# A change to a kernel

A Trainium2 kernel in raw Bass. Each change is traced through the code before it is run; then its result is given, and at the end why.

## The inputs

From the reference program:

~~~python
kernel_name = 'mk_xattn_seq_d2_seqx_r4_999e5a'
~~~

The reference program's inputs, by name, type and shape:

~~~text
x: float32 [1, 2048, 256]
ctx_768: float32 [1, 1601, 192]
L0_xattn_W_proj: float32 [192, 256]
L0_xattn_b_proj: float32 [256]
L0_xattn_g_state: float32 [256]
L0_xattn_beta_state: float32 [256]
L0_xattn_g_input: float32 [256]
L0_xattn_beta_input: float32 [256]
L0_xattn_g_out: float32 [256]
L0_xattn_beta_out: float32 [256]
L0_xattn_W_u: float32 [512, 256]
L0_xattn_b_u: float32 [256]
L0_xattn_W_r: float32 [512, 256]
L0_xattn_b_r: float32 [256]
L0_xattn_W_n: float32 [512, 256]
L0_xattn_b_n: float32 [256]
L1_xattn_ln1_g: float32 [256]
L1_xattn_ln1_b: float32 [256]
L1_xattn_ln2_g: float32 [256]
L1_xattn_ln2_b: float32 [256]
L1_xattn_ln3_g: float32 [256]
L1_xattn_ln3_b: float32 [256]
L1_xattn_sa_wq: float32 [256, 256]
L1_xattn_sa_bq: float32 [256]
L1_xattn_sa_wk: float32 [256, 256]
L1_xattn_sa_bk: float32 [256]
L1_xattn_sa_wv: float32 [256, 256]
L1_xattn_sa_bv: float32 [256]
L1_xattn_sa_wo: float32 [256, 256]
L1_xattn_sa_bo: float32 [256]
L1_xattn_ca_wq: float32 [256, 256]
L1_xattn_ca_bq: float32 [256]
L1_xattn_ca_wk: float32 [256, 192]
L1_xattn_ca_bk: float32 [256]
L1_xattn_ca_wv: float32 [256, 192]
L1_xattn_ca_bv: float32 [256]
L1_xattn_ca_wo: float32 [256, 256]
L1_xattn_ca_bo: float32 [256]
L1_xattn_mlp_w1: float32 [1024, 256]
L1_xattn_mlp_b1: float32 [1024]
L1_xattn_mlp_w2: float32 [256, 1024]
L1_xattn_mlp_b2: float32 [256]
~~~

## The kernel

This version passes the check below. Parts that the changes do not touch are left out, as marked.

~~~python
from contextlib import ExitStack
import numpy as np
import concourse.bass as bass
from concourse import mybir
F32 = mybir.dt.float32
F32R = mybir.dt.float32r
I32 = mybir.dt.int32
ALU = mybir.AluOpType
ACT = mybir.ActivationFunctionType
AX = mybir.AxisListType.X
P = 128
T = 2048
# ... lines 13 to 16 left out
CHUNK = 512
CHUNKS = T // CHUNK
TPC = CHUNK // P
LT = -(-L // P)
LLAST = L - (LT - 1) * P
HEADS, HD = 16, 16
GROUPS = 4
GH = HEADS // GROUPS
GP = GROUPS // 2
HID = 4 * D
SCALE = HD ** -0.5
# ... lines 28 to 30 left out
ROWS = 3 * HD
# ... lines 32 to 45 left out
BOUND = 32.0 / SCALE
AMGM = 64.0
COLS = ["L0_xattn_g_state", "L0_xattn_beta_state", "L0_xattn_g_input",
        "L0_xattn_beta_input", "L0_xattn_b_r", "L1_xattn_ln1_g", "L1_xattn_ln1_b",
        "L1_xattn_ln2_g", "L1_xattn_ln2_b", "L1_xattn_ln3_g", "L1_xattn_ln3_b",
        "L1_xattn_sa_bq", "L1_xattn_sa_bk", "L1_xattn_ca_bq", "L1_xattn_ca_bk",
        "L1_xattn_mlp_b1"]
ROWS0 = ["L0_xattn_b_u", "L0_xattn_b_n", "L0_xattn_g_out", "L0_xattn_beta_out"]
ROWS1 = ["L1_xattn_sa_bv", "L1_xattn_sa_bo", "L1_xattn_ca_bo", "L1_xattn_mlp_b2"]
NCOL = 2 * (len(COLS) - 1) + HID // P
# ... lines 56 to 66 stand in the diff
LOOK = 3
FLAG_STEP, FLAG_LOAD = 59, 61
END = CHUNK // 2
END_TILES = TPC // 2
END_HIDDEN = (0, 1, 6, 7)
END_TURN = 4
END_OUT = (2, 3, 4, 5)
END_EARLY = 6
class Map:
    def __init__(self, nc, start, end):
        self.nc, self.at, self.end = nc, start, end
    def region(self, nbytes):
        off = self.at
        self.at += -(-nbytes // 32) * 32
        assert self.at <= self.end, (self.at, self.end)
        return off
    def put(self, name, shape, dt, off):
        return self.nc.alloc_sbuf_tensor_at(name, shape, dt, offset=off)
    def new(self, name, shape, dt):
        return self.put(name, shape, dt, self.region(int(np.prod(shape[1:])) * 4))
# ... lines 87 to 93 left out
def wait(eng, s, value):
    if not isinstance(value, int) or value > 0:
        eng.wait_ge(s, value)
def pieces(keys):
    return [(n, min(CHUNK, keys - n)) for n in range(0, keys, CHUNK)]
def program(nc, d, out):
    ctx = ExitStack()
    with ctx:
        build(nc, ctx, d, out)
def build(nc, ctx, d, out):
    def sem(name):
        return ctx.enter_context(nc.semaphore(name))
    m = Map(nc, -(-nc.sbuf_base // 32) * 32, nc.sbuf_usable_end)
    ident = m.new("ident", [P, P], F32)
# ... lines 108 to 114 stand in the diff
    small = m.new("small", [P, 288], F32)
    flag = m.new("flag", [1, 3], I32)
    oKST = m.region(HP * T * 4)
    oV = m.region(TILES * HEADS * 32 * 4)
    oQST = m.region(HP * CHUNK * 4)
    oP = m.region(4 * 2 * CHUNK * 4)
    oON = m.region(GROUPS * CHUNK * 4 + 2 * CHUNK * 4)
    oREC = m.region(CHUNK * 4)
    oWOP = m.region(GROUPS * D * 4)
    oXH = m.region(TPC * D * 4 + 2 * CHUNK * 4)
    Rp = m.new("Rp", [HEADS, NPART, CHUNK], F32)
# ... lines 126 to 132 left out
    ONF = m.put("ONF", [P, GP, CHUNK], F32, oON)
    SUMS = m.put("SUMS", [P, CHUNK], F32, oON + GP * CHUNK * 4)
    OT = m.put("OT", [P, 2, CHUNK], F32, oON + GROUPS * CHUNK * 4)
    REC = m.put("REC", [P, CHUNK], F32, oREC)
    WOP = m.put("WOP", [P, GP, D], F32, oWOP)
    XH = m.put("XH", [P, TPC, D], F32, oXH)
    HC = m.put("HC", [P, 2, CHUNK], F32, oXH + TPC * D * 4)
    W1 = m.put("W1", [P, 2, HID], F32, oW1)
    W2 = m.put("W2", [P, HID // P, D], F32, oKST + -(-HP * LPAD * 4 // 32) * 32)
    oHOLE = oKST + -(-HP * LPAD * 4 // 32) * 32 + HID // P * D * 4
    assert oHOLE + HID * 4 <= oV
    W1H = [m.put("W1H0", [P, HID], F32, oHOLE), m.put("W1H1", [P, HID], F32, oV + LT * HEADS * 32 * 4)]
    assert (TILES - LT) * HEADS * 32 * 4 >= HID * 4 and GP * D * 4 + CHUNK * 4 <= GROUPS * D * 4
# ... lines 146 to 153 stand in the diff
    PARTS = s.new("PARTS", [P, 2, NPART, CHUNK], F32)
    R = s.new("R", [HEADS, CHUNK], F32)
    oCAWQ = s.region(2 * D * 4)
    CAWQ = m.put("CAWQ", [P, 2, D], F32, oCAWQ)
    CAWQL = m.put("CAWQL", [P, 2, D], F32, oCAWQ)
    CAWQH = m.put("CAWQH", [P, 2, D], F32, oON + GP * CHUNK * 4 + CHUNK * 4)
    assert GP * CHUNK * 4 + CHUNK * 4 + 2 * D * 4 <= GROUPS * CHUNK * 4
    NQ = m.put("NQ", [P, CHUNK], F32, oQST + 7 * CHUNK * 4)
    KPARTS = m.put("KPARTS", [P, 2, NPART, CHUNK], F32, oW1)
    PX2 = m.put("PX2", [P, 2, 2, CHUNK], F32, oW1)
# ... lines 164 to 168 left out
    ctxT = s.new("ctxT", [P, 2, LPAD], F32)
    WQ = s.new("WQ", [P, 2, D], F32)
    s = Map(nc, oKST + 2 * T * 4, oV)
    CHI = s.new("CHI", [P, 2, LPAD], F32)
    CLO = s.new("CLO", [P, 2, LPAD], F32)
    CN = s.new("CN", [P, LT, 2 * CW], F32)
    WN = s.new("WN", [P, 2, D + 1], F32)
# ... lines 176 to 184 left out
    CF = s.new("CF", [P, 2, 4, P], F32)
    XT = s.new("XT", [P, 2, CHUNK], F32)
    RPS = s.new("RPS", [P, 2, P], F32)
    TR = s.new("TR", [P, 2, P], F32)
    rows0 = s.new("rows0", [P, len(ROWS0), D], F32)
    W0 = m.put("W0", [P, 3, 4, D], F32, oON)
    CN32 = m.put("CN32", [P, LT, CW], F32, oON)
    XH1 = m.put("XH1", [P, 2, D], F32, oXH + 6 * D * 4)
    XHS = m.put("XHS", [P, 2, 2, D], F32, oXH + 8 * D * 4)
    UZ = m.put("UZ", [P, D], F32, oREC)
    CZ = m.put("CZ", [P, D], F32, oREC + D * 4)
# ... lines 196 to 201 left out
    CF4 = s.new("CF4", [P, TPC, 4, P], F32)
    XHS4 = s.new("XHS4", [P, TPC, 2, D], F32)
    TR4 = s.new("TR4", [P, TPC, 2, P], F32)
    RPS4 = s.new("RPS4", [P, TPC, 2, P], F32)
    TU4 = s.new("TU4", [P, TPC, D], F32)
    CD4 = s.new("CD4", [P, TPC, D], F32)
    E4 = s.new("E4", [P, TPC, D], F32)
# ... lines 209 to 224 left out
    PS = ctx.enter_context(nc.psum_tensor("PS", [P, 8, CHUNK], F32))
# ... lines 226 to 231 left out
    def col(name, c=0):
        i = 2 * COLS.index(name) + c
        return cols[:, i:i + 1]
# ... lines 235 to 257 left out
    per = """scores exp pv heads paired decided sums sums_taken normed y y_taken hat hT hc hc_lo unit unit_taken gelu mlp
        mlp_taken out_ready flag_row flag wop""".split()
    only_cross = ("gelu", "mlp", "mlp_taken", "out_ready", "decided")
    A = [{n: sem(f"{('self', 'cross')[a]}_{n}") for n in per if a or n not in only_cross} for a in range(2)]
# ... lines 262 to 266 left out
    s_vst = [sem(f"v_cross_loaded{g}") for g in range(GP)]
# ... lines 268 to 295 left out
    for n in range(CHUNKS):
# ... lines 297 to 299 left out
        stage3.append([(10 * n + i,) + e for i, e in enumerate(ks + vs[:2] + norms[:1] + qs + vs[2:] + norms[1:])])
    counts = {"squares": 6 * CHUNKS - 4 * CHUNKS, "v_unit_taken": 0, "norms_taken": CHUNKS}
    for e in sum(stage3, []):
        name = {"v": "v_unit_taken", "norm": "norms_taken"}.get(e[1], "squares")
        counts[name] += 1
        taken3.append((S[name], counts[name]))
        done3.append((done3[-1] if done3 else 0) + (e[1] != "norm"))
# ... lines 307 to 334 left out
        n = i if i < CHUNKS else CHUNKS + (i - CHUNKS) // 2 if i < 3 * CHUNKS else i - CHUNKS
        return PARTS[:, mm], S[f"parts_stored{mm}"], n
    def v_parts(n, kr):
        return V[0:kr, n, :, :].rearrange("p (b r) (q e) -> p b (r q) e", r=2, e=HD)
    def wait_parts_stored(eng, n, kind=""):
        for mm in range(2):
            eng.wait_ge(S[f"{kind}parts_stored{mm}"], 16 * n)
    def events(a, first, c):
        NK = NKS[a]
        ev = {t: [] for t in range(GROUPS * NK)}
# ... lines 345 to 353 stand in the diff
                divide_unit(a, g * NK, g)
            elif a == 1:
                divide_unit(0, 0, 0)
        if a == 1 or not first:
            for kind, at in rest.items():
                n = PARTS_OF[kind]
                for j, t in enumerate(at):
                    ev[t].append((o, kind, j // n, j % n, j % n == n - 1))
            ev[HAT_STEP[a]].append((o, "hat", 0, 0, True))
        else:
            for kind, at in FIRST_REST.items():
                for t in at:
                    ev[t].append((0, kind, 0, 0, True))
        if a == 0 and c == CHUNKS - 1:
            ev[FLAG_STEP].append((0, "flag", 0, 0, True))
        return ev
# ... lines 370 to 373 left out
    def _(sp):
# ... lines 375 to 391 left out
        for half in range(2):
            sp.dma_start(CAKV[half * HALF:(half + 1) * HALF, 0, 1], d["cak"][P:CTX, :]).then_inc(S["cols_loaded"], 16)
        sp.dma_start(cols[:], d["cols"]).then_inc(S["cols_loaded"], 16)
# ... lines 395 to 399 left out
        sp.dma_start(spread[:], d["spread"]).then_inc(S["const_loaded"], 16)
# ... lines 401 to 420 left out
        def load_keys(g, cols_, s_to):
            for b, part in enumerate(KBLOCK):
                rows = kd[0][part, g * GH * HD:(g + 1) * GH * HD, cols_] \
                    .rearrange("(j two d) n -> two d j n", two=2, d=HD)
                for odd in range(2):
                    at_ = odd * HALF + b * HD
                    sp.dma_start(KST[0][at_:at_ + HD, 2 * g:2 * g + 2, cols_], rows[odd]).then_inc(s_to, 16)
        def load_key_quarter(n):
            wait_parts_stored(sp, n + 1, "k_")
            load_keys(0, slice(n * CHUNK, (n + 1) * CHUNK), s_kst[0][n])
        for b in range(2, CHUNKS):
            sp.wait_ge(S["l0_q"], 2 * b)
            load_xt(b)
        sp.wait_ge(S["l0_routed"], TILES)
        sp.wait_ge(S["rows1_loaded"], 16 * (len(ROWS1) + 1))
# ... lines 436 to 441 stand in the diff
                pair = 2 * (g if place is None else place)
                for b, part in enumerate(QBLOCK):
                    rows = qd[a][part, g * GH * HD:(g + 1) * GH * HD, bass.ds(c * CHUNK, CHUNK)] \
                        .rearrange("(j two d) n -> two d j n", two=2, d=HD)
                    for odd in range(2):
                        at_ = odd * HALF + b * HD
                        sp.dma_start(QST[at_:at_ + HD, pair:pair + 2, :], rows[odd]).then_inc(s_to, 16)
            def load_shift(c, g, s_to):
                rows = sd[a][:, g * GH:(g + 1) * GH, bass.ds(c * CHUNK, CHUNK)] \
                    .rearrange("r (j two) n -> two r j n", two=2)
# ... lines 452 to 454 left out
            def load_values(g, last):
                sp.wait_ge(A[0]["pv"], last)
# ... lines 457 to 469 left out
                    load_ones(range(2 * g, 2 * g + 2), s_kst[0][CHUNKS + g - 1])
                    load_keys(g, slice(0, T), s_kst[0][CHUNKS + g - 1])
                sp.wait_ge(S["shift_stored"], 16 * CHUNKS)
                for g in range(2, GROUPS):
                    load_q(0, g, s_qst[0][g])
                    load_shift(0, g, s_qst[0][g])
            else:
                wait_parts_stored(sp, 2 * CHUNKS + 1)
                sp.wait_ge(S["shift_stored"], 16 * (CHUNKS + 1))
                sp.wait_ge(S["v_cross_stored"], 16)
# ... lines 480 to 485 stand in the diff
                        rows = kd[1][part, g * GH * HD:(g + 1) * GH * HD, :] \
                            .rearrange("(j two d) n -> two d j n", two=2, d=HD)
                        for odd in range(2):
                            at_ = odd * HALF + b * HD
                            sp.dma_start(KST[1][at_:at_ + HD, 2 * g:2 * g + 2, 0:L], rows[odd]) \
                                .then_inc(s_kst[1][g], 16)
                    load_q(0, g, s_qst[1][g])
                    load_shift(0, g, s_qst[1][g])
                    if g == 1:
                        load_values(g, last)
            def general(f):
                _, c0, n = DECIDES[f]
                sp.wait_ge(A[a]["flag"], decision(f)[2])
                bounded = sp.value_load(flag[0:1, f:f + 1], min_val=0, max_val=1)
                def load_staged_keys(g):
                    for b, part in enumerate(KBLOCK):
                        rows = kd[a][part, g * GH * HD:(g + 1) * GH * HD, :] \
                            .rearrange("(j two d) n -> two d j n", two=2, d=HD)
                        for odd in range(2):
                            at_ = odd * HALF + b * HD
                            sp.dma_start(KST[a][at_:at_ + HD, 0:2, 0:KEYS[a]], rows[odd]).then_inc(G[f]["q"], 16)
# ... lines 507 to 514 left out
                with sp.If(bounded < 1):
# ... lines 516 to 520 left out
                    if f == 2:
                        sp.wait_ge(A[a]["scores"], 2 * steps)
# ... lines 523 to 525 left out
                            sp.wait_ge(s_qst[a][g], 16 * QSLOADS)
                        with sp.Fori(0, n) as c:
                            one(c)
                    sp.wait_ge(G[f]["stored"], 16 * n)
                    load_staged_keys(0)
                    if f < 2:
                        for g in range(GROUPS):
                            load_q(0, g, G[f]["q"])
                            load_shift(0, g, G[f]["q"])
            general(a)
            if a == 0:
# ... lines 537 to 546 stand in the diff
            for c in range(1, CHUNKS):
                for g in range(GROUPS):
# ... lines 549 to 554 stand in the diff
        sp.wait_ge(S["end_stored"], 16 * TPC)
    @block.gpsimd
    def _(gp):
        gp.memset(ctxT[:, :, L:LPAD], 0.0).then_inc(S["pads_cleared"], 1)
        gp.wait_ge(S["pads_cleared"], 1)
        gp.memset(ONES[SUM:SUM + 1, :], 1.0).then_inc(S["pads_cleared"], 1)
        gp.wait_ge(S["pads_cleared"], 2)
        gp.memset(CAKV[HALF:P, 1, 1, :], 0.0).then_inc(S["pads_cleared"], 1)
        gp.wait_ge(S["pads_cleared"], 3)
        gp.memset(V[:], 1.0).then_inc(S["v_cleared"], 1)
        def store_parts(u, dst, n, w, mm, place=None):
            buffer, stored, _ = part_buffer(u if place is None else place)
# ... lines 567 to 581 left out
        gp.tensor_scalar(W0[:, 2, 0:2, :], W0[:, 2, 0:2, :], 0.5, None, ALU.mult).then_inc(S["w0_halved"], 1)
# ... lines 583 to 599 left out
        with gp.Fori(0, CHUNKS - 1) as c:
            for tt in range(TPC):
                gp.wait_ge(A[1]["out_ready"], c * TPC + tt + 1)
# ... lines 603 to 607 left out
    def _(act):
# ... lines 609 to 682 left out
        def routed_out(b):
            act.wait_ge(S["l0_pv"], LT * (b + 1))
            wait(act, S["l0_routed"], TPC * b)
            act.copy(OC[:, 0, :], PS[:, 4, :])
            act.copy(OC[0:SUM + 1, 1, :], PS[0:SUM + 1, 5, :]).then_inc(S["l0_oc"], 1)
# ... lines 688 to 700 left out
        def state_hat(i):
            if i is None:
# ... lines 703 to 758 left out
        def slot(k):
# ... lines 760 to 771 left out
            if g is not None:
# ... lines 773 to 776 left out
            if g is not None:
                update(g)
            if j == 0:
                piece(n + 3)
                if g is not None:
# ... lines 782 to 784 left out
                if r is not None:
                    concat(r)
            else:
# ... lines 788 to 791 left out
                if r is not None:
                    concat(r)
                if g is not None:
                    candidate(g)
            if h is not None:
# ... lines 797 to 802 left out
        for a in range(2):
            NK, at = NKS[a], A[a]
# ... lines 805 to 811 left out
            def chunk(c, first):
                for t in range(steps):
                    kr = key_rows(a, t % NK)
                    for half in range(2):
                        h = (c * steps + t) * 2 + half
                        act.wait_ge(at["scores"], h + 1)
                        if half == 0:
                            wait(act, at["pv"], c * steps + t + 1 - PLACES[a] // 2)
                            if a == 1 and first and t < 2:
                                act.wait_ge(A[0]["pv"], HALVES // 2 - 2 + 2 * t)
# ... lines 822 to 855 left out
    def _(pe):
# ... lines 857 to 911 left out
        for kind, n in START:
# ... lines 913 to 1071 left out
        def slot(k):
# ... lines 1073 to 1075 left out
            if j == 0:
# ... lines 1077 to 1083 left out
                if g is not None:
# ... lines 1085 to 1089 left out
                if r is not None:
                    route(r)
                l0_scores(n + 3)
                if g is not None:
                    candidate(g)
                l0_pv(n + 1)
                if r is not None:
                    hats(r)
                if h is not None:
# ... lines 1099 to 1101 left out
            def maxima(i):
                if i < len(ms):
                    max_piece(ms[i])
                elif ms and i == 4:
# ... lines 1106 to 1109 left out
            if r is not None:
# ... lines 1111 to 1115 left out
            if g is not None:
# ... lines 1117 to 1121 left out
            if r is not None:
                hats(r)
            if g is not None:
                candidate(g)
            if h is not None:
# ... lines 1127 to 1138 left out
        for a in range(2):
            NK, at = NKS[a], A[a]
            steps = GROUPS * NK
            def decide(f):
                row_ready = decision(f)[0]
                pe.wait_ge(A[DECIDES[f][0]]["flag_row"], row_ready)
                pe.matmul(PS[0:1, 7, 0:HEADS], sm(TB + f, 1, HEADS), ident[0:HEADS, 0:HEADS], start=True,
                          stop=True).then_inc(A[DECIDES[f][0]]["flag_row"], 1)
# ... lines 1147 to 1149 left out
            def load_flag(f):
                pe.wait_ge(A[DECIDES[f][0]]["flag"], decision(f)[2])
                return pe.value_load(flag[0:1, f:f + 1], min_val=0, max_val=1)
            def general(f, bounded):
# ... lines 1154 to 1173 left out
                with pe.If(bounded < 1):
                    if f == 1:
                        pe.wait_ge(A[0]["exp"], HALVES)
# ... lines 1177 to 1195 left out
            def scores(c, n, first, a=a, at=at, NK=NK, steps=steps):
# ... lines 1197 to 1210 left out
                if a == 1 and first and n < LOOK:
                    pe.wait_ge(A[0]["exp"], HALVES - 2 + n)
# ... lines 1213 to 1219 left out
            def pv(c, t, a=a, at=at, NK=NK, steps=steps):
# ... lines 1221 to 1225 left out
                if kt == 0:
                    wait(pe, at["heads"], c * GROUPS + g)
                    if a == 1 and c == 0 and g == 0:
                        pe.wait_ge(A[0]["heads"], CHUNKS * GROUPS)
                for j in range(GH):
                    ins = pe.matmul(PS[32 * j:32 * j + 32, 6, :], V[0:kr, kt, 2 * (g // 2 * GH + j) + g % 2, :],
                                    exp_place(a, 2 * (c * steps + t) + j // 2)[0:kr, j % 2, :],
                                    start=(kt == 0), stop=(kt == NK - 1))
                ins.then_inc(at["pv"], 1)
            def bank7_taken(c, kind, i, at=at):
                q = c - 1
# ... lines 1237 to 1243 stand in the diff
                             "flag": (A[1]["flag"], decision(2 if c == CHUNKS else 1)[2])}[kind]
# ... lines 1245 to 1256 stand in the diff
                    hi, lo = CAWQH[:, c, w].bitcast(F32R), CAWQL[:, c, w].bitcast(F32R)
                else:
                    hi, lo = W1H[c][:, w].bitcast(F32R), W1L[:, c, w].bitcast(F32R)
                h_hi, h_lo = HCH[c][:, span].bitcast(F32R), HCL[:, c, span].bitcast(F32R)
                pe.matmul(out_, hi, h_hi, start=(c == 0), stop=False)
                pe.matmul(out_, lo, h_hi, start=False, stop=False)
                return pe.matmul(out_, hi, h_lo, start=False, stop=(c == 1))
            def piece(kind, i, q, part, at=at):
                first, last = part == 0, part == PARTS_OF[kind] - 1
                def share(n):
                    w = n // PARTS_OF[kind]
                    return range(part * w, (part + 1) * w)
                if kind == "y":
                    if i == 0 and first:
                        pe.wait_ge(at["normed"], (q + 1) * GP)
                        pe.wait_ge(at["wop"], 16)
                    for g in share(GP):
                        ins = pe.matmul(PS[:, 7, 0:D], ONF[:, g, i * P:(i + 1) * P], WOP[:, g, :],
                                        start=(g == 0), stop=(g == GP - 1))
                    if last:
                        ins.then_inc(at["y"], 1)
                if kind == "h":
                    pe.wait_ge(at["hat"], q + 1)
# ... lines 1280 to 1302 left out
            def chunk(c, first):
                ev = events(a, first, c)
# ... lines 1305 to 1307 left out
                for t in range(steps):
# ... lines 1309 to 1311 left out
                        loaded = load_flag(2)
                    if t == 0:
                        if a == 1 and first:
                            self_pv(CHUNKS - 1, GROUPS * NKS[0] - 1)
                        if not first:
                            pv(c - 1, steps - 1)
                        scores(c, 1, first)
                        scores(c, 2, first)
                    else:
                        if 2 * t + 2 < 2 * steps:
# ... lines 1322 to 1336 stand in the diff
                    if 2 * t + 3 < 2 * steps:
                        scores(c, 2 * t + 3, first)
                return loaded
            bounded = chunk(0, True)
            if a == 1:
                general(2, bounded)
                pe.wait_ge(S["w1_split"], 2)
                pe.wait_ge(S["w2_loaded"], 16)
            for c in range(1, CHUNKS):
                bounded = chunk(c, False)
# ... lines 1347 to 1350 left out
            sums(CHUNKS, 0)
            q = CHUNKS - 1
            units = HID // P
            def end_projection(g, i):
                return pe.matmul(PS[:, i, 0:D], ONF[:, g, i * P:(i + 1) * P], WOP[:, g, :],
                                 start=(g == 0), stop=(g == GP - 1))
            def end_turn(half):
                pe.wait_ge(at["hat"], q + 1 + half)
# ... lines 1359 to 1374 left out
            pe.wait_ge(at["normed"], CHUNKS * GP - 1)
            for i in range(TPC):
                end_projection(0, i)
            for half in range(2):
                pe.wait_ge(at["normed"], CHUNKS * GP + half)
# ... lines 1380 to 1395 left out
    def _(ve):
        ch = Chain(ve, S["dve_chain"])
        def rsqrt(n, link, i=0, ag=None, y=None, tmp=None):
            y = sm(NY + i, n) if y is None else y
            v, a_, b_, bits = (sm(o, n) for o in tmp or (NVAR, NA, NB, NI))
            ag = AG + 2 * i if ag is None else ag
            var = sm(ag, 2 * n).rearrange("p (n two) -> p n two", two=2)[:, :, 1:2].rearrange("p n o -> p (n o)")
            link(ve.tensor_scalar(v, var, EPS, None, ALU.add))
            link(ve.tensor_scalar(bits.bitcast(I32), v.bitcast(I32), 1, None, ALU.logical_shift_right))
            link(ve.tensor_scalar(y.bitcast(I32), bits.bitcast(I32), -1.0, float(0x5f3759df),
                                  ALU.mult, ALU.add))
            for _ in range(3):
                link(ve.tensor_tensor(a_, y, y, ALU.mult))
                link(ve.scalar_tensor_tensor(out=b_, in0=a_, scalar=-0.5, in1=v, op0=ALU.mult, op1=ALU.mult))
                link(ve.scalar_tensor_tensor(out=y, in0=b_, scalar=1.5, in1=y, op0=ALU.add, op1=ALU.mult))
# ... lines 1411 to 1415 left out
        def two(dst, src, link):
            link(ve.tensor_copy(dst[0].bitcast(F32R), src))
            return ve.tensor_tensor(dst[1].bitcast(F32R), src, dst[0], ALU.subtract)
        def parts(i, w, mm):
            u = 2 * i + mm
            hi, lo = (PARTS[:, mm, r, 0:w] for r in range(NPART))
            ve.tensor_tensor(SQ[:, mm, 0:w].bitcast(F32R), lo, lo, ALU.mult).then_inc(S["squares"], 1)
            ve.wait_ge(S["squares"], u + 1)
            ch(ve.tensor_copy(hi.bitcast(F32R), lo))
            ve.tensor_tensor(lo.bitcast(F32R), lo, hi, ALU.subtract).then_inc(S["parts_ready"], 1)
            ve.wait_ge(S["parts_ready"], u + 1)
        def lower_parts(u, w, mm):
            ve.wait_ge(S["squares"], u + 1)
            hi, lo = (part_buffer(u)[0][:, r, 0:w] for r in range(NPART))
            ve.tensor_tensor(lo.bitcast(F32R), lo, hi, ALU.subtract).then_inc(S["parts_ready"], 1)
            ve.wait_ge(S["parts_ready"], u + 1)
        def k_norm(i, a, n, w, bank=6):
# ... lines 1433 to 1436 left out
            if n == CHUNKS - 1:
                ch(ve.tensor_reduce(sm(KMT + a, 1, HEADS), sm(KM + 4 * a, 4, HEADS), AX, ALU.max))
                ch(ve.tensor_scalar(sm(NCF + a, 1, HEADS), sm(KMT + a, 1, HEADS), -1.0 / (2 * AMGM), None,
                                    ALU.mult))
# ... lines 1441 to 1444 left out
        def q_norm(i, n, bank):
            ve.wait_ge(S["norms"], i + 1)
            ch(ve.tensor_scalar(R[:], PS[0:HEADS, bank, :], sm(NCF + 1, 1, HEADS), -AMGM / 2,
                                ALU.mult, ALU.add))
# ... lines 1449 to 1454 left out
        def q_lo(b, mm):
            ve.wait_ge(S["l0_q_hi"], 2 * b + mm + 1)
            bank, q = q_bank(b, mm), QP[b % 2]
            if mm == 0:
                ins = ve.tensor_tensor(q[:, 1, :].bitcast(F32R), PS[:, bank, :], q[:, 0, :], ALU.subtract)
            else:
                ins = ve.tensor_tensor(q[HALF:P, 2, :].bitcast(F32R), PS[HALF:P, bank, :], q[HALF:P, 2, :],
                                       ALU.subtract)
# ... lines 1463 to 1472 left out
        for kind, n in START:
# ... lines 1474 to 1483 left out
            ve.tensor_tensor(v_features(n, kr), PS[0:kr, n % 4, 0:D].rearrange("p (b r e) -> p b r e", r=2, e=HD),
                             CABV[0:kr].rearrange("p (b r e) -> p b r e", r=2, e=HD),
                             ALU.add).then_inc(S["ctx_taken_dve"], 1)
        negmax(0)
        ve.wait_ge(S["ctx_hi"], len(CTX_PARTS))
        ve.tensor_tensor(CLO[:, 0, :].bitcast(F32R), ctxT[:, 0, :], CHI[:, 0, :], ALU.subtract)
        ve.tensor_tensor(CLO[0:SUM, 1, :].bitcast(F32R), ctxT[0:SUM, 1, :], CHI[0:SUM, 1, :], ALU.subtract) \
            .then_inc(S["ctx_lo"], 1)
        ve.wait_ge(S["ctx_hi"], len(CTX_PARTS) + 1)
        ve.tensor_tensor(CN[:, 0:LT - 1, CW:2 * CW].bitcast(F32R), CN32[:, 0:LT - 1, :],
                         CN[:, 0:LT - 1, 0:CW], ALU.subtract)
        ve.tensor_tensor(CN[0:LLAST, LT - 1, CW:2 * CW].bitcast(F32R), CN32[0:LLAST, LT - 1, :],
# ... lines 1496 to 1502 stand in the diff
                         ALU.subtract).then_inc(S["ctx_lo"], 1)
        def context_keys(n):
            for e in CONTEXT_KEYS.get(n, ()):
                i = e[1]
                if e[0] == "norm":
                    k_norm(i, 1, i, pcs[i][1], context_bank(e))
                else:
                    lower_parts(CK + i, pcs[i // 2][1], i % 2)
        def x_stats(tiles):
            if tiles.start == 0:
# ... lines 1513 to 1523 left out
            ve.scalar_tensor_tensor(out=sm(NMX, TILES), in0=mean, scalar=-1.0, in1=sm(NYX, TILES),
                                    op0=ALU.mult, op1=ALU.mult).then_inc(S["x_normed"], 1)
        def self_shift(c):
            if c:
                ch(ve.tensor_copy(R[:], NQ[32 * c:32 * c + HEADS, :]))
            ch(ve.tensor_scalar(R[:], R[:] if c else NQ[0:HEADS, :], sm(NCF, 1, HEADS), -AMGM / 2, ALU.mult, ALU.add))
            shift_rows(c)
        def qkv(entries):
            for u, kind, n, w, mm in entries:
# ... lines 1533 to 1537 left out
                elif kind == "norm":
# ... lines 1539 to 1544 left out
                elif kind == "v":
# ... lines 1546 to 1551 left out
                    ve.tensor_tensor(v_features(n, P),
                                     PS[:, qkv_bank(u), 0:D].rearrange("p (b r e) -> p b r e", r=2, e=HD),
                                     row("L1_xattn_sa_bv").rearrange("p (b r e) -> p b r e", r=2, e=HD),
                                     ALU.add).then_inc(S["v_unit_taken"], 1)
                else:
                    lower_parts(SQK + 4 * (n // CHUNK) + 2 * "kq".index(kind) + mm, w, mm)
        def lower(n):
            kr = key_rows(1, n % LT)
            ve.wait_ge(S["l0_exp"], n + 1)
            ve.tensor_tensor(PL[0:kr, n % RING, :].bitcast(F32R), PEXP[0:kr, n % RING, :], PH[0:kr, n % RING, :],
                             ALU.subtract).then_inc(S["l0_lo"], 1)
        def norms(r, f, h):
            if r is not None:
                ve.wait_ge(S["l0_routed"], r + 1)
                ch(ve.reciprocal(sm(RS0), PS[:, 6, D:D + 1]))
                ch(ve.tensor_scalar(E1[:], PS[:, 6, 0:D], sm(RS0), None, ALU.mult))
                stats(E1[:], 1, ch)
            first = 0 if f is not None else 1 if r is not None else 2
            last = 2 if h is not None else 1 if r is not None else 0
            if last >= first:
                rsqrt(last - first + 1, ch, i=first)
            if r is not None:
                ve.tensor_scalar(XHS[:, r % 2, 1, :], E1[:], sm(AG + 2), sm(NY + 1), ALU.subtract, ALU.mult) \
                    .then_inc(S["l0_hat"], 1)
                ve.wait_ge(S["l0_hat"], r + 1)
            if h is not None:
                next_hat(h, AG + 4, NY + 2)
        def next_hat(h, mean, y):
            wait(ve, S["ln1_T"], h - 1)
            ve.tensor_scalar(XH1[:, h % 2, :], X[:, h, :], sm(mean), sm(y), ALU.subtract, ALU.mult) \
                .then_inc(S["ln1_hat"], 1)
            ve.wait_ge(S["ln1_hat"], h + 1)
        def gates(g):
            if g is None:
# ... lines 1586 to 1588 left out
            ve.tensor_tensor(uz, PS[:, gate_bank(g), D:2 * D], row("L0_xattn_b_u"), ALU.add) \
                .then_inc(S["l0_ubiased"], 1)
            ve.wait_ge(S["l0_ubiased"], g + 1)
            ve.scalar_tensor_tensor(out=rps, in0=tr, scalar=1.0, in1=state_of(g)[0][:, 0:2, :],
                                    op0=ALU.add, op1=ALU.mult).then_inc(S["l0_rps"], 1)
            ve.wait_ge(S["l0_rps"], g + 1)
        def finish(f, mean=AG, y=NY, into=(2, STAT, AG)):
            if f is None:
                return
            xt, e2 = X[:, f, :], work_of(f)[6]
            ch(ve.scalar_tensor_tensor(out=e2, in0=e2, scalar=sm(mean), in1=row("L0_xattn_g_out"),
                                       op0=ALU.subtract, op1=ALU.mult))
            ve.scalar_tensor_tensor(out=xt, in0=e2, scalar=sm(y), in1=row("L0_xattn_beta_out"),
                                    op0=ALU.mult, op1=ALU.add).then_inc(S["l0_x1"], 1)
# ... lines 1603 to 1605 left out
        def candidate_sum(g):
            ve.wait_ge(S["l0_candps"], g + 1)
            ve.tensor_tensor(work_of(g)[4], PS[:, gate_bank(g), 0:D], row("L0_xattn_b_n"), ALU.add) \
                .then_inc(S["l0_candz"], 1)
            ve.wait_ge(S["l0_candz"], g + 1)
        def new_state(g, into=(0, STAT, AG)):
# ... lines 1612 to 1614 left out
            ch(ve.tensor_tensor(e2, cd, xt, ALU.subtract))
            ch(ve.scalar_tensor_tensor(out=e2, in0=tu, scalar=1.0, in1=e2, op0=ALU.add, op1=ALU.mult))
            ch(ve.scalar_tensor_tensor(out=e2, in0=e2, scalar=0.5, in1=xt, op0=ALU.mult, op1=ALU.add))
            i, st, ag = into
            stats(e2, i, ch, st, ag)
        def candidate(g):
            if g is None:
# ... lines 1622 to 1631 left out
        def routed_scales():
            pairs = sm(AG4, 2 * TPC).rearrange("p (n two) -> p n two", two=2)
            mean, var = (pairs[:, :, i:i + 1].rearrange("p n o -> p (n o)") for i in range(2))
            for _ in range(2):
                ch(ve.tensor_tensor(var, var, sm(RS4, TPC), ALU.mult))
            rsqrt4(TPC + 2)
            ch(ve.tensor_tensor(sm(SC4, TPC), sm(NY4, TPC), sm(RS4, TPC), ALU.mult))
            ve.scalar_tensor_tensor(out=sm(SB4, TPC), in0=mean, scalar=-1.0, in1=sm(SC4, TPC), op0=ALU.mult,
                                    op1=ALU.mult).then_inc(S["l0_scaled"], 1)
# ... lines 1641 to 1688 left out
        def slot(k):
# ... lines 1690 to 1714 left out
            def maxima(i):
                if i < len(ms):
                    max_taken(ms[i])
                elif ms and i == 4:
# ... lines 1719 to 1745 left out
        for a in range(2):
            NK, at = NKS[a], A[a]
            def decide(f):
# ... lines 1749 to 1751 left out
                of, at = DECIDES[f][0], A[DECIDES[f][0]]
                ch(ve.tensor_reduce(sm(QMT, 1, HEADS), sm(QM + c0, n, HEADS), AX, ALU.max))
                ve.tensor_tensor(sm(TB + f, 1, HEADS), sm(QMT, 1, HEADS), sm(KMT + of, 1, HEADS), ALU.mult) \
# ... lines 1755 to 1757 left out
                ve.tensor_scalar(flag[0:1, f:f + 1], sm(FM, 1, 1), BOUND * BOUND, None, ALU.is_le) \
                    .then_inc(at["flag"], 1)
                ve.wait_ge(at["flag"], made)
            def general(f):
                bounded = ve.value_load(flag[0:1, f:f + 1], min_val=0, max_val=1)
# ... lines 1763 to 1783 left out
                        with ve.Fori(0, DECIDES[f][2]) as c:
                            one(c)
            if a == 0:
                decide(0)
                for c in range(1, CHUNKS):
                    self_shift(c)
            general(a)
            def copy_heads(c, g, at=at, NK=NK):
                u = c * GROUPS + g - 1
                ve.wait_ge(at["pv"], (u + 1) * NK)
# ... lines 1794 to 1800 stand in the diff
                    elif a == 1 and g == 1 and c == 0:
                        ve.wait_ge(A[0]["y"], CHUNKS * TPC)
# ... lines 1803 to 1824 stand in the diff
                ch(ve.reciprocal(part, part))
                if half == 0:
                    return
                pair = ONF[:, (g - 1) % GROUPS // 2, :]
                ve.tensor_tensor(pair, pair, REC[:], ALU.mult).then_inc(at["normed"], 1)
                ve.wait_ge(at["normed"], u)
            def standardise(q, at=at):
                rsqrt(TPC, ch)
                for tt in range(TPC):
                    ins = ve.tensor_scalar(
                        XH[:, tt, :], X[:, bass.ds(q * TPC + tt, 1), :].rearrange("p o d -> p (o d)"),
                        sm(AG + 2 * tt), sm(NY + tt), ALU.subtract, ALU.mult)
                ins.then_inc(at["hat"], 1)
                ve.wait_ge(at["hat"], q + 1)
            def piece(kind, i, q, a=a, at=at):
                if kind == "wq":
                    ve.wait_ge(S["saw_loaded"], 64)
                    ch(ve.tensor_copy(CAWQH[:].bitcast(F32R), CAWQ[:]))
                    ve.tensor_tensor(CAWQL[:].bitcast(F32R), CAWQ[:], CAWQH[:], ALU.subtract) \
                        .then_inc(S["wq_split"], 1)
                if kind == "w1":
                    if i == 0:
                        ve.wait_ge(S["w1_loaded"], 16)
                    ch(ve.tensor_copy(W1H[i][:].bitcast(F32R), W1[:, i, :]))
                    ve.tensor_tensor(W1L[:, i, :].bitcast(F32R), W1[:, i, :], W1H[i][:], ALU.subtract) \
                        .then_inc(S["w1_split"], 1)
                if kind in "yo":
                    xt = X[:, bass.ds(q * TPC + i, 1), :].rearrange("p o d -> p (o d)")
                if kind == "y":
                    ve.wait_ge(at["y"], q * TPC + i + 1)
                    ve.tensor_tensor(XH[:, i, :], PS[:, 7, 0:D], row(("L1_xattn_sa_bo", "L1_xattn_ca_bo")[a]),
                                     ALU.add).then_inc(at["y_taken"], 1)
                    ve.wait_ge(at["y_taken"], q * TPC + i + 1)
                    ch(ve.tensor_tensor(xt, XH[:, i, :], xt, ALU.add))
                    stats(xt, i, ch)
                if kind == "h":
                    ln = ("L1_xattn_ln2_", "L1_xattn_ln3_")[a]
                    ve.wait_ge(at["hT"], 2 * q + i + 1)
                    ve.tensor_scalar(HC[:, i, :], PS[:, 7, :], col(ln + "g", i), col(ln + "b", i),
                                     ALU.mult, ALU.add).then_inc(at["hc"], 1)
                    ve.wait_ge(at["hc"], 2 * q + i + 1)
                    ch(ve.tensor_copy(HCH[i][:].bitcast(F32R), HC[:, i, :]))
                    ve.tensor_tensor(HCL[:, i, :].bitcast(F32R), HC[:, i, :], HCH[i][:], ALU.subtract) \
                        .then_inc(at["hc_lo"], 1)
                    ve.wait_ge(at["hc_lo"], 2 * q + i + 1)
                if kind == "u":
                    ve.wait_ge(at["unit"], 2 * q + i + 1)
                    wait(ve, S[f"parts_stored{i}"], 16 * (CQ // 2 + q - CHUNKS))
                    ve.tensor_scalar(PARTS[:, i, 1, :], PS[:, 7, :], col("L1_xattn_ca_bq", i), None, ALU.add) \
# ... lines 1874 to 1878 left out
                if kind == "m":
                    ve.wait_ge(at["unit"], HID // P * q + i + 1)
                    ve.tensor_scalar(HIDT[:, i, :], PS[:, 7, :], col("L1_xattn_mlp_b1", i), None, ALU.add) \
                        .then_inc(at["unit_taken"], 1)
                    ve.wait_ge(at["unit_taken"], HID // P * q + i + 1)
                if kind == "o":
                    ve.wait_ge(at["mlp"], q * TPC + i + 1)
                    ve.tensor_tensor(XH[:, i, :], PS[:, 7, 0:D], row("L1_xattn_mlp_b2"), ALU.add) \
                        .then_inc(at["mlp_taken"], 1)
                    ve.wait_ge(at["mlp_taken"], q * TPC + i + 1)
                    ve.tensor_tensor(XH[:, i, :], XH[:, i, :], xt, ALU.add).then_inc(at["out_ready"], 1)
                    ve.wait_ge(at["out_ready"], q * TPC + i + 1)
            def end():
                q = CHUNKS - 1
                def lower(half):
                    ve.wait_ge(at["hc"], 2 * (q + 1 + half))
                    for i in range(2):
# ... lines 1896 to 1902 stand in the diff
                    ve.tensor_tensor(ONF[:, 1, span], ONF[:, 1, span], REC[:, span], ALU.mult) \
                        .then_inc(at["normed"], 1)
                for half in range(2):
                    tiles = range(half * END_TILES, (half + 1) * END_TILES)
                    ve.wait_ge(at["y"], q * TPC + (half + 1) * END_TILES)
                    for i in tiles:
                        ins = ve.tensor_tensor(XH[:, i, :], PS[:, i, 0:D], row("L1_xattn_ca_bo"), ALU.add)
                    ch(ins)
                    for i in tiles:
                        ins = ve.tensor_tensor(X[:, q * TPC + i, :], XH[:, i, :], X[:, q * TPC + i, :], ALU.add)
# ... lines 1913 to 1922 left out
                    for i in tiles:
                        ins = ve.tensor_scalar(XH[:, i, :], X[:, q * TPC + i, :], sm(AG + 2 * i), sm(NY + i),
                                               ALU.subtract, ALU.mult)
                    ins.then_inc(at["hat"], 1)
                lower(1)
                ve.wait_ge(at["hat"], q + 2)
                for i in range(TPC):
                    ins = ve.tensor_tensor(X[:, q * TPC + i, :], X[:, q * TPC + i, :], row("L1_xattn_mlp_b2"), ALU.add)
                ch(ins)
                for i in range(TPC):
                    ve.wait_ge(at["mlp"], q * TPC + i + 1)
                    ve.tensor_tensor(XH[:, i, :], PS[:, END_OUT[i], 0:D], X[:, q * TPC + i, :], ALU.add) \
                        .then_inc(at["out_ready"], 1)
            def chunk(c, first):
                ev = events(a, first, c)
                for t in range(GROUPS * NK):
                    for o, kind, i, part, last in ev[t]:
                        co = c if o == a else CHUNKS
                        if kind == "copy":
                            copy_heads(co, i, A[o], NKS[o])
                        elif kind == "sums":
                            sums(co, i, A[o])
                        elif kind == "divide":
                            divide(co, i, part, o, A[o])
                        elif kind == "hat":
                            standardise(co - 1, A[o])
                        elif kind == "flag":
                            decide(2 if a == 1 else 1)
                        elif last:
                            piece(kind, i, co - 1, a=o, at=A[o])
# ... lines 1953 to 1962 left out
            end()
INPUTS = ["x", "xT", "ctxT", "ctx1", "Wq", "Wr1", "cabv", "Wu", "Wr", "Wn", "saq", "sak", "sav", "caq", "cak", "cav",
          "sawo", "cawo", "w1T", "w2T", "cols", "rows0", "rows1", "headsum", "ident", "spread", "ones"]
def kernel(**inputs):
# ... lines 1967 to 1972 left out
    def by_block(w):
        return w.reshape((GP, 2, GH, HD) + w.shape[1:]).swapaxes(1, 2).reshape(w.shape)
    lower = (_np.arange(P) // HD % 2 == 0).astype(_np.float32)
    data = {
# ... lines 1977 to 1986 left out
        "cols": _np.concatenate([v[n].reshape(-1, P).T for n in COLS] + [lower[:, None], 1 - lower[:, None]], 1),
# ... lines 1988 to 1991 left out
    spread = _np.zeros((P, P), _np.float32)
    for p in range(P):
        for half in range(2):
            headsum[p, half, 8 * half + p // HD] = 1.0
        spread[p ^ HD, p] = 1.0
    ones = _np.ones((NPART, HP * T), _np.float32)
    data.update(headsum=headsum, spread=spread, ident=_np.eye(P, dtype=_np.float32), ones=ones)
# ... lines 1999 to 2008 left out
~~~

## The check

Each version is built for the chip and then run in the instruction-level simulator with its race detector on. The run must end, and the outputs must be finite and agree with the reference within bounds. A version can fail by a data race, a semaphore race, a deadlock, NaN or inf, wrong values, a read of memory that it has not written, or a refusal by the build. The simulator fills memory that was never written with NaN and refuses most reads of bytes that still belong to an earlier tile.

## Change 1, to the kernel above

~~~diff
--- before.py
+++ after.py
@@ -56,11 +56,11 @@
 LOWER, UPPER = NCOL, NCOL + 1
 PARTS_OF = {"y": 1, "h": 1, "u": 2, "n": 2, "m": 2, "o": 4, "flag": 1, "w1": 1, "wq": 1}
 REST = [
-    {"y": [5, 8, 11, 14], "h": [19, 22], "u": [27, 27, 40, 40], "n": [54, 54]},
-    {"y": [5, 7, 9, 11], "h": [17, 18], "m": [20, 20, 22, 22, 24, 24, 27, 27, 29, 29, 31, 31, 33, 33, 35, 35],
+    {"y": [8, 10, 12, 14], "h": [19, 22], "u": [27, 27, 40, 40], "n": [54, 54]},
+    {"y": [8, 9, 10, 11], "h": [17, 18], "m": [20, 20, 22, 22, 24, 24, 27, 27, 29, 29, 31, 31, 33, 33, 35, 35],
      "o": [37, 37, 37, 37, 41, 41, 41, 41, 45, 45, 45, 45, 49, 49, 49, 49]},
 ]
-LAST_REST = {"y": [5, 7, 9, 11], "h": [16, 17], "u": [20, 20, 22, 22], "n": [30, 30], "flag": [36], "w1": [42, 45]}
+LAST_REST = {"y": [8, 9, 10, 11], "h": [16, 17], "u": [20, 20, 22, 22], "n": [30, 30], "flag": [36], "w1": [42, 45]}
 FIRST_REST = {"wq": [20]}
 HAT_STEP = (16, 13)
 GELU_STEP = 36
@@ -108,7 +108,6 @@
     spread = m.new("spread", [P, P], F32)
     headsum = m.new("headsum", [P, 2, HEADS], F32)
     headR = m.new("headR", [P, 2, HEADS], F32)
-    spreadR = m.new("spreadR", [P, P], F32)
     cols = m.new("cols", [P, NCOL + 2], F32)
     rows1 = m.new("rows1", [P, len(ROWS1), D], F32)
     X = m.new("X", [P, TILES, D], F32)
@@ -146,8 +145,6 @@
     HCH = [m.put("HCH0", [P, CHUNK], F32, oWOP + GP * D * 4), m.new("HCH1", [P, CHUNK], F32)]
     HCL = m.put("HCL", [P, 2, CHUNK], F32, oXH + TPC * D * 4)
     W1L = m.put("W1L", [P, 2, HID], F32, oW1)
-    RECH = m.put("RECH", [P, CHUNK], F32, oREC)
-    SUML = m.put("SUML", [P, CHUNK], F32, oON + GP * CHUNK * 4)
     HIDT = m.put("HIDT", [P, HID // P, CHUNK], F32, oSCR)
     s = Map(nc, oSCR, m.at)
     SQ = s.new("SQ", [P, 2, CHUNK], F32)
@@ -345,9 +342,9 @@
         def divide_unit(o, t, g):
             ev[t].append((o, "copy", g, 0, True))
             if g % 2 == 0:
-                ev[t + 2].append((o, "sums", g, 0, True))
-                ev[t + 3].append((o, "divide", g, 0, False))
-                ev[t + 4].append((o, "divide", g, 1, True))
+                ev[t + 4].append((o, "sums", g, 0, True))
+                ev[t + 4].append((o, "divide", g, 0, False))
+                ev[t + 5].append((o, "divide", g, 1, True))
         o, rest = (a, REST[a]) if not first else (0, LAST_REST)
         for g in range(GROUPS):
             if g or not first:
@@ -436,6 +433,10 @@
         load_ones(range(0, 2), s_kst[0][0])
         for n in range(CHUNKS - 1):
             load_key_quarter(n)
+        def turn_sums(a, u):
+            sp.wait_ge(A[a]["paired"], u)
+            sp.dma_start(REC[0:P - HD, :], SUMS[HD:P, :]).then_inc(A[a]["sums"], 16)
+            sp.dma_start(OT[HD:P, 1, :], SUMS[0:P - HD, :]).then_inc(A[a]["sums"], 16)
         for a in range(2):
             steps = GROUPS * NKS[a]
             def load_q(c, g, s_to, place=None):
@@ -480,6 +481,8 @@
                 for g in range(GROUPS):
                     last = (CHUNKS - 1) * GROUPS * NKS[0] + (g + 1) * NKS[0]
                     sp.wait_ge(A[0]["scores"], 2 * last)
+                    if g == GP:
+                        turn_sums(0, CHUNKS * GP - 1)
                     if g == GROUPS - 1:
                         sp.wait_ge(A[1]["decided"], 1)
                     for b, part in enumerate(KBLOCK):
@@ -537,10 +540,12 @@
                 sp.dma_start(WOP[:], d["sawo"].rearrange("(g p) n -> p g n", p=P)).then_inc(A[0]["wop"], 16)
             else:
                 load_values(GROUPS - 1, HALVES // 2)
+                turn_sums(0, CHUNKS * GP)
                 sp.dma_start(W1[:], d["w1T"].rearrange("(c p) n -> p c n", p=P)).then_inc(S["w1_loaded"], 16)
                 sp.dma_start(W2[:], d["w2T"].rearrange("(c p) n -> p c n", p=P)).then_inc(S["w2_loaded"], 16)
                 sp.wait_ge(A[0]["y"], CHUNKS * TPC)
                 sp.dma_start(WOP[:], d["cawo"].rearrange("(g p) n -> p g n", p=P)).then_inc(A[1]["wop"], 16)
+                turn_sums(1, 1)
                 general(2)
             wait_parts_stored(sp, (2 + a) * CHUNKS)
             sp.wait_ge(S["shift_stored"], 16 * CHUNKS * (a + 1))
@@ -549,6 +554,13 @@
                     sp.wait_ge(A[a]["scores"], ((c - 1) * steps + (g + 1) * NKS[a]) * 2)
                     load_q(c, g, s_qst[a][g])
                     load_shift(c, g, s_qst[a][g])
+                    if g == 0 and c > 1:
+                        turn_sums(a, (c - 1) * GP)
+                    if g == 1 and (a == 0 or c > 1):
+                        turn_sums(a, (c - 1) * GP + 1)
+            if a == 1:
+                turn_sums(1, (CHUNKS - 1) * GP)
+                turn_sums(1, CHUNKS * GP - 1)
         for i in range(TILES - TPC, TILES):
             sp.wait_ge(A[1]["out_ready"], i + 1)
             sp.dma_start(out[i * P:(i + 1) * P, :], XH[:, i % TPC, :]).then_inc(S["end_stored"], 16)
@@ -1237,7 +1249,7 @@
                 if kind == "o":
                     pe.wait_ge(at["mlp_taken"], q * TPC + i + 1)
                     return
-                s_, value = {"sums": (at["sums_taken"], c * GP + i // 2), "y": (at["y_taken"], q * TPC + i + 1),
+                s_, value = {"y": (at["y_taken"], q * TPC + i + 1),
                              "h": (at["hc"], 2 * q + i + 1), "u": (at["unit_taken"], 2 * q + i + 1),
                              "n": (S["norms_taken"], 3 * CHUNKS + q + 1),
                              "m": (at["unit_taken"], HID // P * q + i + 1),
@@ -1245,12 +1257,7 @@
                 pe.wait_ge(s_, value)
             def sums(c, g, at=at):
                 pe.wait_ge(at["paired"], c * GP + g // 2)
-                if at is A[1] and c == CHUNKS:
-                    pe.matmul(PS[:, 7, :], spread[:], SUMS[:], start=True, stop=True).then_inc(at["sums"], 1)
-                    return
-                pe.matmul(PS[:, 7, :], spreadR[:].bitcast(F32R), RECH[:].bitcast(F32R), start=True, stop=False)
-                pe.matmul(PS[:, 7, :], spreadR[:].bitcast(F32R), SUML[:].bitcast(F32R), start=False, stop=True) \
-                    .then_inc(at["sums"], 1)
+                pe.matmul(PS[:, 7, :], spread[:], SUMS[:], start=True, stop=True).then_inc(at["sums_taken"], 1)
             def hidden(kind, out_, i, c, span):
                 w = slice(i * P, (i + 1) * P)
                 if kind == "u":
@@ -1322,15 +1329,13 @@
                             scores(c, 2 * t + 2, first)
                         pv(c, t - 1)
                     for o, kind, i, part, last in ev[t]:
-                        if kind in ("copy", "divide", "hat", "w1", "wq"):
+                        if kind in ("copy", "sums", "divide", "hat", "w1", "wq"):
                             continue
                         if held is not None and part == 0:
                             bank7_taken(*held)
                         co = c if o == a else CHUNKS
                         held = (co, kind, i, A[o])
-                        if kind == "sums":
-                            sums(co, i, A[o])
-                        elif kind == "flag":
+                        if kind == "flag":
                             decide(2 if a == 1 else 1)
                         else:
                             piece(kind, i, co - 1, part, at=A[o])
@@ -1496,7 +1501,6 @@
                          CN[0:LLAST, LT - 1, 0:CW], ALU.subtract).then_inc(S["ctx_lo"], 1)
         ve.wait_ge(S["const_loaded"], 16 * (3 + len(ROWS0)))
         ve.tensor_copy(headR[:].bitcast(F32R), headsum[:])
-        ve.tensor_copy(spreadR[:].bitcast(F32R), spread[:])
         ve.wait_ge(S["ctx_hi"], len(CTX_PARTS) + 2)
         ve.tensor_tensor(KA[:, 1, :].bitcast(F32R), CAKV[:, 0, 0, :], KA[:, 0, :], ALU.subtract)
         ve.tensor_tensor(KA[HALF:P, 2, :].bitcast(F32R), CAKV[HALF:P, 0, 1, :], KA[HALF:P, 2, :],
@@ -1794,7 +1798,6 @@
                 half, pair = OT[:, (g - 1) % 2, :], ONF[:, (g - 1) % GROUPS // 2, :]
                 ve.tensor_copy(half, PS[:, 6, :]).then_inc(at["heads"], 1)
                 ve.wait_ge(at["heads"], u + 1)
-                end = at is A[1] and c == CHUNKS
                 if g % 2:
                     if g == 1 and 0 < c < CHUNKS:
                         ve.wait_ge(at["y"], c * TPC)
@@ -1803,22 +1806,16 @@
                     ve.tensor_scalar(pair, half, cols[:, LOWER:LOWER + 1], None, ALU.mult)
                     ch(ve.tensor_scalar(SUMS[:], half, cols[:, UPPER:UPPER + 1], None, ALU.mult))
                 else:
-                    ins = ve.scalar_tensor_tensor(out=SUMS[:], in0=half, scalar=cols[:, LOWER:LOWER + 1], in1=SUMS[:],
-                                                  op0=ALU.mult, op1=ALU.add)
-                    if end:
-                        ins.then_inc(at["paired"], 1)
-                    else:
-                        ch(ins)
-                        ch(ve.tensor_copy(RECH[:].bitcast(F32R), SUMS[:]))
-                        ve.tensor_tensor(SUML[:].bitcast(F32R), SUMS[:], RECH[:], ALU.subtract) \
-                            .then_inc(at["paired"], 1)
                     ch(ve.scalar_tensor_tensor(out=pair, in0=half, scalar=cols[:, UPPER:UPPER + 1], in1=pair,
                                                op0=ALU.mult, op1=ALU.add))
+                    ve.scalar_tensor_tensor(out=SUMS[:], in0=half, scalar=cols[:, LOWER:LOWER + 1], in1=SUMS[:],
+                                            op0=ALU.mult, op1=ALU.add).then_inc(at["paired"], 1)
             def sums(c, g, at=at):
                 u = c * GP + g // 2
-                ve.wait_ge(at["sums"], u)
-                ve.tensor_copy(REC[:], PS[:, 7, :]).then_inc(at["sums_taken"], 1)
-                ve.wait_ge(at["sums_taken"], u)
+                ve.wait_ge(at["sums"], 32 * u)
+                ch(ve.tensor_scalar(REC[:], REC[:], cols[:, LOWER:LOWER + 1], None, ALU.mult))
+                ch(ve.scalar_tensor_tensor(out=REC[:], in0=OT[:, 1, :], scalar=cols[:, UPPER:UPPER + 1], in1=REC[:],
+                                           op0=ALU.mult, op1=ALU.add))
             def divide(c, g, half, a=a, at=at):
                 u = c * GP + g // 2
                 part = REC[:, half * D:(half + 1) * D]
@@ -1896,7 +1893,7 @@
                         part = slice(half * END, (half + 1) * END)
                         ve.tensor_tensor(HCL[:, i, part].bitcast(F32R), HC[:, i, part], HCH[i][:, part],
                                          ALU.subtract).then_inc(at["hc_lo"], 1)
-                ve.wait_ge(at["sums"], CHUNKS * GP)
+                ve.wait_ge(at["sums_taken"], 1)
                 for half in range(2):
                     span = slice(half * END, (half + 1) * END)
                     ch(ve.reciprocal(REC[:, span], PS[:, 7, span]))
~~~

### Trace

1. The diff, in order.
- REST and LAST_REST: "y" moves to steps 8,10,12,14 (self) and 8,9,10,11 (cross and last).
- `spreadR`, `RECH` and `SUML` go.
- `divide_unit`: sums and divide part 0 move to t+4, divide part 1 to t+5.
- SP gains `turn_sums`: two DMAs, SUMS to REC[0:112] and SUMS to OT[16:128, 1], each adding 16 to `sums`.
- Calls to it: hand-over branch (g == GP), after the last values load, after the cross WOP load, inside the c/g load loop, and after that loop for a == 1.
- PE: `bank7_taken` loses "sums". `sums` keeps only the fp32 end matmul, which increments `sums_taken`. The chunk loop skips "sums".
- DVE: the `spreadR` copy goes; `copy_heads` orders pair before SUMS; `sums` waits for 32*u and blends REC with OT; `end` waits `sums_taken` >= 1.

2. Does the DMA swap match the old matmul? `spread[p ^ HD, p] = 1.0` sends row p^16 to p. Where p//16 is even the partner is p+16, and REC[p] = SUMS[p+16]. Where it is odd the partner is p-16, and OT[p,1] = SUMS[p-16]. `LOWER` masks REC and `UPPER` masks OT, so the values agree.

3. Are the uncopied rows finite? REC[112:128] takes no DMA data and is multiplied by LOWER = 0 there (112//16 = 7, odd). D = 256, and UZ at oREC plus CZ at oREC + D*4 overlay the whole 2048 bytes of REC in layer 0. `work_of`, which picks these buffers, is left out; nothing printed shows a NaN there. OT[0:16,1] holds the copied heads and is multiplied by 0.

4. Can the DMA into OT[:,1] overtake a reader? For even g, `half` is OT[:, 1, :]. Its readers are the chained pair operation and the SUMS operation that carries `.then_inc(at["paired"], 1)`. SP waits `paired` >= u. Both reads end before that increment is passed, so this closes.

5. Are two DMAs on one semaphore safe? Each adds 16, and the reader waits for 32*u, the full count of both. The Trainium skill's DMA page says only the full count shows that the data landed. The next turn waits for `paired` = u+1, which DVE increments after its `sums` wait for u, so no increment from a later pair can fill the earlier count. SUMS is rewritten only by the next odd copy, NK steps after, behind the event at t+4.

6. Bank 7 without the "sums" event. In a later chunk the first bank-7 event on PE is now y, i = 0. It waits `at["normed"]` >= (q+1)*GP, and DVE increments that after its earlier bank-7 reads in queue order. The initial value of `held` is in left-out lines, but the `normed` wait gives order on its own.

7. Which u belongs to which moment? u = c*GP + g//2 with GP = 2. Chunk 0, g=2 gives u=1 (its g=0 has no unit, as `if g or not first`). Chunk 1, g=0 gives u=2, at step 0. Chunk 1, g=2 gives u=3, at step 32. Chunk 2, g=0 gives u=4, and so on.

8. SP for a=0, first trips. The `flag` wait and the earlier loads come before the loop. c=1, g=0: waits `scores` >= 2*16 = 32, loads, no turn. c=1, g=1: waits 64, loads, then turn_sums(0, 1), which needs paired 1, made by DVE at chunk 0 step 32. PE reaches that without a unit being divided, since chunk 0 has no y event. DVE takes it at step 36. This one closes. c=1, g=2 waits 96; g=3 waits 128.

9. SP, c=2, g=0. The line is `sp.wait_ge(A[a]["scores"], ((c - 1) * steps + (g + 1) * NKS[a]) * 2)` with steps = 64 and NKS = 16: (64 + 16)*2 = 160. Only after it come load_q, load_shift and then `if g == 0 and c > 1: turn_sums(a, (c - 1) * GP)`, which is turn_sums(0, 2). The question is whether the scores can reach 160 before u=2 is turned.

10. Who needs u=2? DVE in chunk 1, step 4, runs `sums(1, 0)`: u = 2, `ve.wait_ge(at["sums"], 64)`. So far `sums` holds 32 from u=1. DVE stops there until SP issues turn_sums(0, 2). The divides at steps 4 and 5 follow it, and the second carries `normed` to 2.

11. PE in chunk 1. Step t issues scores(2t+2), pv(t-1), the events, then scores(2t+3). At t=8 it issues scores(1, 18), the index counting halves, then the event y, i=0. `piece` has `pe.wait_ge(at["normed"], (q + 1) * GP)` with q = 0, so `normed` >= 2. Score halves issued by then: 128 + 19 = 147, indices 0 to 18 of chunk 1. The 160th would be index 31, issued around t=14 or 15. PE has one program order for these waits, so it cannot go past y.

12. The cycle is: PE at step 8 waits for `normed` 2; DVE at step 4 waits for `sums` 64; SP waits for `scores` 160, at most 147 present; the scores come only from PE. Does any other call turn u=2 for a=0? The calls for a=0 are c=1 g=1 (u=1), c=2 g=0 (u=2), c=2 g=1 (u=3), c=3 g=0 (u=4), c=3 g=1 (u=5), then CHUNKS*GP - 1 = 7 and 8 in the a=1 branch. None issues u=2 earlier. Hunk lines 549 to 554 print the whole loop body, with no hidden wait or call between.

13. Does the g=1 branch share the fault? For c=2, g=1 the wait is 192, reached around step 31, and u=3 is paired at step 32 and wanted at step 36. It is well placed; only the g=0 unit is turned one group late. The cross loop has the same shape: its y is also at step 8, with u=(c-1)*GP turned only after group 0 of that chunk is scored.

14. Can the general branch avoid it? `If(bounded < 1)` redoes the shift rows and reloads keys but leaves this loop intact, and the order of instructions on each queue is fixed. No DMA latency matters, since SP never issues the copy.

15. Weighing. The data movement, masks, semaphore counts and bank 7 all hold on the printed lines. The circle of PE, DVE and SP in chunk 1 of the self attention is certain on every schedule and comes before any output. The run is expected to stop with the three queues waiting on one another.

Verdict before the run: it deadlocks (chance of passing: 4 in 100).

### Result

The version read memory that it had not written, or went out of bounds.

~~~text
RuntimeError: Attempt to read data for sbuf tensor REC_66 (id: 23) accessed memory that's potentially conflicting with
  - UZ_115 (line 84, 
~~~

## Trying a fix

The message, cut after `UZ_115 (line 84,`, refuses a read of `REC_66`: some of its bytes still belong to UZ. The first `turn_sums` writes `REC[0:P - HD, :]`, partitions 0 to 111. DVE's `sums` then reads `REC[:]`, so 112 to 127 still carry layer 0's UZ. Masking by zero does not undo a read; the deleted `tensor_copy(REC[:], PS[:, 7, :])` wrote all 128. A repair must read only turned rows of REC and write all rows before `divide`; accumulating in OT, whole since `copy_heads`, needs no new cross-queue order. The same placement of turns also needs mending: unit (c - 1) * GP waits for scores behind it (trace steps 9 to 12), and self unit 6 of chunk 3 is never turned: the calls give 1 to 5, 7, 8.

~~~diff
--- before.py
+++ after.py
@@ -552,13 +552,13 @@
             for c in range(1, CHUNKS):
                 for g in range(GROUPS):
+                    if g == 0 and c > 1:
+                        turn_sums(a, (c - 1) * GP)
                     sp.wait_ge(A[a]["scores"], ((c - 1) * steps + (g + 1) * NKS[a]) * 2)
                     load_q(c, g, s_qst[a][g])
                     load_shift(c, g, s_qst[a][g])
-                    if g == 0 and c > 1:
-                        turn_sums(a, (c - 1) * GP)
                     if g == 1 and (a == 0 or c > 1):
                         turn_sums(a, (c - 1) * GP + 1)
+            turn_sums(a, (CHUNKS - 1) * GP)
             if a == 1:
-                turn_sums(1, (CHUNKS - 1) * GP)
                 turn_sums(1, CHUNKS * GP - 1)
         for i in range(TILES - TPC, TILES):
@@ -1814,7 +1814,9 @@
                 u = c * GP + g // 2
                 ve.wait_ge(at["sums"], 32 * u)
-                ch(ve.tensor_scalar(REC[:], REC[:], cols[:, LOWER:LOWER + 1], None, ALU.mult))
-                ch(ve.scalar_tensor_tensor(out=REC[:], in0=OT[:, 1, :], scalar=cols[:, UPPER:UPPER + 1], in1=REC[:],
+                ch(ve.tensor_scalar(OT[:, 1, :], OT[:, 1, :], cols[:, UPPER:UPPER + 1], None, ALU.mult))
+                ch(ve.scalar_tensor_tensor(out=OT[0:P - HD, 1, :], in0=REC[0:P - HD, :],
+                                           scalar=cols[0:P - HD, LOWER:LOWER + 1], in1=OT[0:P - HD, 1, :],
                                            op0=ALU.mult, op1=ALU.add))
+                ch(ve.tensor_copy(REC[:], OT[:, 1, :]))
             def divide(c, g, half, a=a, at=at):
                 u = c * GP + g // 2
~~~

REC is read only in the 112 rows that the copy filled, and the final copy writes all 128 before the reciprocal. Self units are now turned 1 to 8 in order, cross units 1 to 7, each before its y event needs it. Unit 7 of the self attention still waits for score 480, which does not need unit 7 divided first. The remaining risk lies in left-out lines: the start value of `held`, bank 7 order, and the ownership rule for REC after a DMA write. A pass is likely. Chance of passing: 77 in 100.

The patched version passed the check.

The run confirms that REC's unwritten rows are no longer read, and that the turns before the `scores` wait, with self unit 6 added, let the program finish with agreeing outputs; it was not run on a chip. The patch cures both faults and gives up one more DVE copy per unit. The mask, the copy and the moved turns were tested only together, so no hunk is proven alone. The statement before the patch that a repair must read only turned rows of REC is too strict: a full-width write of REC ordered before the turn's copy would also give every row its owner.

## Why change 1 failed

The deciding rule comes from the check: most reads of bytes that still belong to an earlier tensor are refused, whatever the values are multiplied by afterwards. Before the change the first write of a unit's sums into REC was full width, so every row had its owner before the reciprocal read it.

The second fault has its own rule: SP runs its waits in program order, so a copy that the current chunk needs must not stand behind a wait for scores that PE issues only after using that copy. Every unit that DVE waits for also needs a turn of its own. The old PE matmul stood in PE's own order and needed no SP turn.

On a chip the stale read alone should do no harm (not run): 112 // 16 = 7 is odd, so LOWER is 0 there, and the left-over layer-0 values are finite unless layer 0 itself failed. The failing version as a whole would still hang there, from the fault in the turns.

The trace in hindsight. Step 3 went wrong. It found exactly these bytes, "REC[112:128] takes no DMA data", and the overlay by UZ and CZ, then asked only whether they were finite and multiplied by 0. The check's own text refuses such a read whatever the mask does.

The circle of steps 9 to 12 is real by the printed lines, but it lies in chunk 1, step 4, after the refused read at chunk 0, step 36; step 15 ranked it first wrongly. The run did not reach it. The patched version lacks it: at c=2, g=0 SP turns u=2 before it waits for `scores` 160.

Step 12 listed the a=0 calls without noticing that unit 6 is missing. So step 13's "only the g=0 unit is turned one group late" does not cover every g=0 unit: in self attention it holds for units 2 and 4, while unit 6 is not turned at all. Step 15's claim that the data movement holds on the printed lines repeats the error of step 3. Its claim that the semaphore counts hold is false too: with no turn for self unit 6, DVE's wait for `sums` 192 could never be met.

To carry over. When a full-width write to a buffer that overlays older tensors is replaced by a partial one, compare the written partitions with those of the first read; a zero mask does not make an unwritten operand acceptable to this check. Place each fault found in program order before ranking them.
